# A change to a kernel

A Trainium2 kernel in raw Bass. Each change is traced through the code before it is run; then its result is given, and at the end why.

## The inputs

The reference program's inputs, by name, type and shape:

~~~text
x: float32 [128, 128, 256]
ctx_1024: float32 [128, 128, 256]
L0_attn_W_qkv: float32 [256, 768]
L0_attn_b_qkv: float32 [768]
L0_attn_W_proj: float32 [256, 256]
L0_attn_b_proj: float32 [256]
L0_xattn_Wi_w: float32 [8, 768]
L0_xattn_Wi_b: float32 [8]
L0_xattn_Wf_w: float32 [8, 768]
L0_xattn_Wf_b: float32 [8]
L0_xattn_gn_w: float32 [256]
L0_xattn_gn_b: float32 [256]
L0_ffn_W1: float32 [1024, 256]
L0_ffn_b1: float32 [1024]
L0_ffn_W2: float32 [256, 1024]
L0_ffn_b2: float32 [256]
L0_ffn_scale: float32 []
~~~

## The kernel

This version passes the check below. Parts that the changes do not touch are left out, as marked.

~~~python
from contextlib import ExitStack
import math
import numpy as np
import concourse.bass as bass
from concourse import mybir
F32 = mybir.dt.float32
BF16 = mybir.dt.bfloat16
F32R = mybir.dt.float32r
ACT = mybir.ActivationFunctionType
ALU = mybir.AluOpType
AX_X = mybir.AxisListType.X
P = 128
D = 256
S = 128
G = 4
N = G * S
KD = D // P
HID = 1024
KH = HID // P
HEADS = 8
HD = D // HEADS
R = 4
CB = 4
U = D // CB
# ... lines 25 to 28 left out
BIAS_ROW = R
# ... lines 30 to 34 left out
class Stage:
# ... lines 36 to 38 left out
    def on(self, it):
        return not isinstance(it, int) or self.first <= it <= self.last
class Counter:
    def __init__(self, handle, stage, per, base):
        self.h, self.stage, self.per, self.base = handle, stage, per, base
    def at(self, it, k):
        if isinstance(it, int) and it < self.stage.first:
            return self.base
        if isinstance(it, int) and it > self.stage.last:
            return self.base + self.stage.steps * self.per
        return it * self.per + (self.base + k - self.stage.first * self.per)
# ... lines 50 to 53 left out
        self.it, self.k = it, 0
# ... lines 55 to 71 left out
def build(nc, x, ctx_in, W_qkv, b_qkv, W_proj, b_proj, Wi_w, Wi_b, Wf_w, Wf_b, gn_w, gn_b,
          W1, b1, W2, b2, scale, out):
    NG = x.shape[0] // G
    LAST = NG + 1
    LOOPED = NG - 1 - FIRST_LOOPED
    COMING = Stage(-1, NG - 2)
    SELF = Stage(0, NG - 1)
    CROSS = Stage(1, NG)
    FFN = Stage(2, NG + 1)
    ctx = ExitStack()
    with ctx:
        def sb(name, shape, dt=F32):
            return ctx.enter_context(nc.sbuf_tensor(name, shape, dt))
# ... lines 85 to 87 left out
        def per_step(name, stage, per):
            c = Counter(sem(name), stage, per, 0 if stage is COMING else 1)
            if stage is not COMING:
                opened.append(c)
            return c
# ... lines 93 to 107 left out
        cvp = sb("cvp", [P, D])
        gnw_b = sb("gnw_b", [P, D])
        gnb_b = sb("gnb_b", [P, D])
        sc_b = sb("sc_b", [P, 1])
        b1c = sb("b1c", [P, KH])
        WgT = sb("WgT", [P, 4, 32])
        gbias = sb("gbias", [P, 1])
# ... lines 115 to 124 stand in the diff
        later = sb("later", [P, P], BF16)
        onehot = sb("onehot", [P, HEADS, 32])
        sel_i = sb("sel_i", [P, 32])
        sel_f = sb("sel_f", [P, 32])
        sel_nf = sb("sel_nf", [P, 32])
        ones = sb("ones", [P, P])
        lntau = sb("lntau", [P, 1])
        xin = sb("xin", [P, G, D])
        xn1 = sb("xn1", [P, G, D])
        xn1T = sb("xn1T", [P, KD, N])
        qT = sb("qT", [P, KD, N])
        rowterm = sb("rowterm", [P, G])
        sc = sb("sc", [P, N])
        band_a = sb("band_a", [P, N])
        band_b = sb("band_b", [P, N])
        y = sb("y", [P, N])
# ... lines 141 to 143 left out
        PT = sb("PT", [P, N])
        pxT = sb("pxT", [P, KD, N])
        x2 = sb("x2", [P, G, D])
        xn2 = sb("xn2", [P, G, D])
        xn2T = sb("xn2T", [P, KD, N])
        QKs = sb("QKs", [P, G, HEADS, P])
        ctxn = sb("ctxn", [P, G, D])
        ctxT = sb("ctxT", [P, KD, N])
# ... lines 152 to 164 left out
        em = sb("em", [P, P])
        emT = sb("emT", [P, 32])
# ... lines 167 to 174 left out
        hrs0 = sb("hrs0", [P, G * HEADS])
        htmp = sb("htmp", [P, G * HEADS])
        hrs = sb("hrs", [P, G * HEADS])
        Ng = sb("Ng", [P, G, D])
        x3 = xg
        xn3 = sb("xn3", [P, G, D])
# ... lines 181 to 190 stand in the diff
        ot = sb("ot", [P, G, D])
        stat = [sb(f"stat{i}", [P, G, 6]) for i in range(3)]
        mean = [sb(f"mean{i}", [P, G]) for i in range(3)]
        half_gap = [sb(f"half_gap{i}", [P, G]) for i in range(3)]
        ve = [sb(f"ve{i}", [P, G]) for i in range(3)]
        lv = [sb(f"lv{i}", [P, G]) for i in range(3)]
# ... lines 197 to 201 left out
        TAB = [bank("TA"), bank("TB")]
        UAB = [bank("UA"), bank("UB")]
        DD = bank("DD")
        QQ = bank("QQ")
        PV = bank("PV")
        GT = bank("GT")
        UP = UAB + [PV, TAB[1]]
        QKB = [TAB[0], QQ, GT, DD]
# ... lines 210 to 212 left out
        raw = hs_all[:, :, :].rearrange("p a b -> p (a b)")
# ... lines 214 to 224 left out
        RAWB = UAB + [PV, GT, DD, QQ] + UAB
# ... lines 226 to 230 left out
        s_idz = sem("ident_step")
        s_set_pe = sem("setup_pe")
        s_set_v = sem("setup_dve")
        s_pre_a = sem("first_log")
        raw_mm = sem("ffn_weights_turned")
        raw_hi = sem("ffn_weights_copied")
        raw_lo = sem("ffn_weights_rest")
        x_loaded = per_step("x_loaded", COMING, 16)
        ctx_loaded = per_step("ctx_loaded", SELF, 16)
# ... lines 240 to 245 stand in the diff
        xn2T_mm = per_step("xn2T_mm", CROSS, 2)
        qT_mm = per_step("qT_mm", COMING, 2)
        gate_mm = per_step("gate_mm", CROSS, 1)
        xn3T_mm = per_step("xn3T_mm", FFN, 2)
        score_mm = per_step("score_mm", SELF, 1)
        gram_mm = per_step("gram_mm", FFN, 1)
        up_mm = per_step("up_mm", FFN, KH)
# ... lines 253 to 256 left out
        em_mm = per_step("em_mm", CROSS, 1)
# ... lines 258 to 261 left out
        down_mm = per_step("down_mm", FFN, G)
        gT_mm = per_step("gT_mm", FFN, 1)
        adapt_mm = per_step("adapt_mm", FFN, G)
# ... lines 265 to 268 left out
        xn3T_ok = per_step("xn3T_ok", FFN, 2)
        xn3h_ok = per_step("xn3h_ok", FFN, 2)
        sc_ok = per_step("sc_ok", SELF, 1)
        QKs_ok = per_step("QKs_ok", CROSS, 8)
        h_ok = per_step("h_ok", FFN, KH)
# ... lines 274 to 280 left out
        HT_ok = per_step("HT_ok", CROSS, G)
        sq_ok = per_step("sq_ok", CROSS, G)
        gT_ok = per_step("gT_ok", FFN, 1)
        xf_ok = per_step("xf_ok", FFN, 1)
        hrs0_ok = per_step("hrs0_ok", CROSS, 1)
        rs0_ok = [per_step("rs0_ok0", COMING, 1), per_step("rs0_ok1", SELF, 1), per_step("rs0_ok2", CROSS, 1)]
        ve_ok = [per_step("ve_ok0", COMING, 1), per_step("ve_ok1", SELF, 1), per_step("ve_ok2", CROSS, 1)]
        xn_ok = [per_step("xn1_ok", COMING, 1), per_step("xn2_ok", SELF, 1), per_step("xn3_ok", CROSS, 1)]
        rowterm_ok = per_step("rowterm_ok", SELF, 1)
        hmean_ok = per_step("hmean_ok", SELF, 1)
# ... lines 291 to 297 stand in the diff
        parts_ok = per_step("parts_ok", CROSS, 1)
        md_ok = per_step("md_ok", CROSS, 1)
        emT_ok = per_step("emT_ok", CROSS, 1)
        zo_ok = per_step("zo_ok", FFN, 1)
        c_ok = per_step("c_ok", CROSS, 2 * G)
        x2_ok = per_step("x2_ok", SELF, G)
# ... lines 304 to 306 left out
        ot_ok = per_step("ot_ok", FFN, G)
# ... lines 308 to 311 left out
        v_chain = Chain(sem("dve_step"), 49)
# ... lines 313 to 316 left out
        row = lambda a: a.rearrange("(o n) -> o n", o=1).broadcast_to([P, a.shape[0]])
        def w1_turned(i):
            return RAWB[i][:, :].rearrange("p (r u c) -> p r u c", r=2, c=CB)
        def w1_parts(i):
            half = slice((i % 2) * 512, (i % 2) * 512 + 512)
            return [w[:, i // 2, half].rearrange("p (r c u) -> p r u c", r=2, c=CB) for w in (W1h, W1l)]
        block = ctx.enter_context(nc.Block())
        @block.sync
        def _(sp):
            def load(dst, src, signal=s_load):
                sp.dma_start(dst, src, allow_slow_non_contiguous=True).then_inc(signal, 16)
            sp.dma_start(xin[:, :, :], x_g[0]).then_inc(x_loaded.h, 16)
# ... lines 329 to 337 left out
            for c in range(CB):
                load(b1c[64 * (c % 2):64 * (c % 2) + 64, c // 2:KH:2],
                     b1.rearrange("(r u c) -> u r c", r=R, c=CB)[:, :, c])
            load(gnw_b[:, :], row(gn_w))
            load(gnb_b[:, :], row(gn_b))
            load(sc_b[:, :], row(scale))
            sp.wait_ge(s_zero, 1)
            for b in range(G):
                for t, w in enumerate((Wi_b, Wf_b)):
                    load(gbias[32 * b + 8 * t:32 * b + 8 * t + 8, 0:1], w.rearrange("(n o) -> n o", o=1), s_gbias)
            load(Ev[BIAS_ROW:BIAS_ROW + 1, :], b2.rearrange("(o n) -> o n", o=1), s_gbias)
# ... lines 349 to 356 stand in the diff
                    for b in range(G):
                        sp.dma_start(Ev[8 * b + r::32, r * U:(r + 1) * U],
                                     xn3[9 + 2 * r:10 + 2 * r, b, :].rearrange("o (c u) -> o c u", c=CB))\
# ... lines 360 to 366 stand in the diff
                if SELF.on(it):
                    sp.wait_ge(ctxT_mm.h, ctxT_mm.at(it, 0))
                    sp.wait_ge(vc_ok.h, vc_ok.at(it, 1))
                    sp.dma_start(ctxn[:, :, :], c_g[it]).then_inc(ctx_loaded.h, 16)
                if CROSS.on(it):
                    sp.wait_ge(parts_ok.h, parts_ok.at(it, 1))
# ... lines 373 to 378 stand in the diff
                    sp.dma_start(o_g[it - 2], ot[:, :, :]).then_inc(stored.h, 16)
            run(sp, step)
            sp.wait_ge(x_loaded.h, x_loaded.at(LAST, 0))
            sp.wait_ge(e_loaded.h, e_loaded.at(LAST, 0))
            sp.wait_ge(ctx_loaded.h, ctx_loaded.at(LAST, 0))
            sp.wait_ge(stored.h, stored.at(LAST + 1, 0))
        @block.gpsimd
        def _(pool):
            for c in opened:
                pool.sem_inc(c.h, 1)
            pool.memset(ident[:, :], 0.0).then_inc(s_idz, 1)
# ... lines 390 to 395 left out
            pool.memset(onehot[:, :, :], 0.0).then_inc(s_idz, 1)
            pool.wait_ge(s_idz, 2)
            pool.affine_select(out=ident[:, :], in_=ident[:, :], compare_op=ALU.not_equal, fill=1.0,
                               base=0, pattern=[[-1, P]], channel_multiplier=1).then_inc(s_ident, 1)
            for t, base, val in ((sel_i, 0, 1.0), (sel_f, -8, 1.0), (sel_nf, -8, -1.0)):
                v = t[:, :].rearrange("p (b h) -> p b h", b=G)
                pool.affine_select(out=v, in_=v, compare_op=ALU.not_equal, fill=val, base=base,
                                   pattern=[[-32, G], [-1, 8]], channel_multiplier=1)
            pool.affine_select(out=pick[0:32, :], in_=pick[0:32, :], compare_op=ALU.not_equal, fill=1.0,
                               base=0, pattern=[[-1, 32]], channel_multiplier=1)
            pool.affine_select(out=ident_h[:, :], in_=ident_h[:, :], compare_op=ALU.not_equal, fill=1.0,
                               base=0, pattern=[[-1, P]], channel_multiplier=1)
            pool.affine_select(out=later[:, :], in_=later[:, :], compare_op=ALU.is_ge, fill=-1e30,
                               base=0, pattern=[[1, P]], channel_multiplier=-1)
            pool.memset(onehot[:, 0:4, 0:1], 1.0)
# ... lines 411 to 429 stand in the diff
            def step(it):
                if CROSS.on(it):
                    pool.wait_ge(x2_ok.h, x2_ok.at(it, 0))
                    pool.wait_ge(xn_ok[2].h, xn_ok[2].at(it, 0))
                    pool.wait_ge(xf_ok.h, xf_ok.at(it, 1))
                    pool.wait_ge(xn3l_ok.h, xn3l_ok.at(it, 2))
                    pool.tensor_tensor(xg[:, :, :], x2[:, :, :], gnb_b[:, :].unsqueeze(1).broadcast_to([P, G, D]),
                                       ALU.add).then_inc(xg_ok.h, 1)
                if SELF.on(it):
# ... lines 439 to 441 left out
                    pool.tensor_tensor(x2[:, :, :], xin[:, :, :], cvp[:, :].unsqueeze(1).broadcast_to([P, G, D]),
                                       ALU.add).then_inc(xb_ok.h, 1)
                if CROSS.on(it):
                    pool.wait_ge(hmean_ok.h, hmean_ok.at(it, 0))
                    pool.wait_ge(pv_mm.h, pv_mm.at(it, 0))
                    pool.tensor_tensor(vc[:, :, :].rearrange("p b (h d) -> p (b h) d", h=HEADS),
                                       ctxn[:, :, :].rearrange("p b (h d) -> p (b h) d", h=HEADS),
                                       hmean[:, :].unsqueeze(2).broadcast_to([P, G * HEADS, HD]),
                                       ALU.subtract).then_inc(vc_ok.h, 1)
                    for b in range(G):
                        pool.wait_ge(HT_ok.h, HT_ok.at(it, b + 1))
                        pool.tensor_tensor(Ng[:, b, :], HT[:, b % 2, 0:D], gnw_b[:, :], ALU.mult)\
# ... lines 454 to 456 left out
        def _(act):
# ... lines 458 to 491 left out
            act.wait_ge(s_set_v, V_BIAS)
            evac_qT(-1, 0)
            evac_qT(-1, 1)
            def step(it):
                a.start(it)
                if FFN.on(it):
                    for c in range(KD):
# ... lines 499 to 501 left out
                        act.activation(xn3T[:, c, :], (QQ, DD)[c][:, :], ACT.Copy).then_inc(xn3T_ok.h, 1)
# ... lines 503 to 507 left out
                if SELF.on(it):
                    act.wait_ge(score_mm.h, score_mm.at(it, 1))
                    act.wait_ge(rowterm_ok.h, rowterm_ok.at(it, 1))
                    for b in range(G):
                        ins = act.activation(sc[:, b * S:(b + 1) * S], TAB[0][:, b * S:(b + 1) * S], ACT.Identity,
# ... lines 513 to 519 left out
                if CROSS.on(it):
# ... lines 521 to 525 left out
                if FFN.on(it):
                    act.preload_act_table(ACT.Gelu)
                def keep_qk(t):
# ... lines 529 to 531 left out
                    for r in range(4):
                        act.activation(QKs[:, 2 * t:2 * t + 2, r::4, :],
                                       QKB[r][:, :].rearrange("p (b f i) -> p b f i", b=2, f=2), ACT.Copy)\
                            .then_inc(QKs_ok.h, 1)
                for i, hc in enumerate(ORDER):
                    if i == 4 and CROSS.on(it):
                        keep_qk(0)
                        keep_qk(1)
                    if FFN.on(it):
                        act.wait_ge(up_mm.h, up_mm.at(it, i + 1))
                        act.activation(hs_all[:, hc, :], UP[i % 4][:, :], ACT.Gelu, bias=b1c[:, hc:hc + 1])\
                            .then_inc(h_ok.h, 1)
                if FFN.on(it) and CROSS.on(it):
# ... lines 545 to 563 left out
                def exps():
                    act.wait_ge(y_ok.h, y_ok.at(it, 1))
                    for b in range(G):
                        ins = act.activation(y[:, b * S:(b + 1) * S], y[:, b * S:(b + 1) * S], ACT.Exp,
# ... lines 568 to 575 left out
                cross, own, coming = CROSS.on(it), SELF.on(it), COMING.on(it)
                if cross:
                    act.wait_ge(md_ok.h, md_ok.at(it, 1))
                    act.activation(em[0:32, :], em[0:32, :], ACT.Exp, scale=-1.0, bias=lntau[0:32, :])\
# ... lines 580 to 586 left out
                if cross:
# ... lines 588 to 593 left out
                if cross:
# ... lines 595 to 599 left out
                if cross:
# ... lines 601 to 609 left out
                if cross:
# ... lines 611 to 623 left out
                if cross:
# ... lines 625 to 634 left out
        def _(dve):
            v = v_chain
            setup = [0]
            def done(ins):
                setup[0] += 1
                ins.then_inc(s_set_v, 1)
                dve.wait_ge(s_set_v, setup[0])
# ... lines 642 to 646 left out
            def ln_moments(i, link):
                even, odd = stat[i][:, :, 0:3], stat[i][:, :, 3:6]
                dve.tensor_tensor(mean[i][:, :], even[:, :, 1], odd[:, :, 1], ALU.add)
                dve.tensor_tensor(half_gap[i][:, :], even[:, :, 1], odd[:, :, 1], ALU.subtract)
                link(dve.tensor_tensor(ve[i][:, :], even[:, :, 2], odd[:, :, 2], ALU.add))
                dve.tensor_scalar(mean[i][:, :], mean[i][:, :], 0.5, None, ALU.mult)
                dve.tensor_scalar(ve[i][:, :], ve[i][:, :], 1.0 / D, EPS, ALU.mult, ALU.add)
                link(dve.scalar_tensor_tensor(half_gap[i][:, :], half_gap[i][:, :], 0.25, half_gap[i][:, :],
                                              ALU.mult, ALU.mult))
                dve.tensor_tensor(ve[i][:, :], ve[i][:, :], half_gap[i][:, :], ALU.add).then_inc(ve_ok[i].h, 1)
            def ln_scale(i, link):
                link(dve.tensor_tensor(nt[i][:, :], rs0[i][:, :], rs0[i][:, :], ALU.mult))
                link(dve.tensor_tensor(nt[i][:, :], nt[i][:, :], ve[i][:, :], ALU.mult))
                link(dve.tensor_scalar(nt[i][:, :], nt[i][:, :], -0.5, 1.5, ALU.mult, ALU.add))
                link(dve.tensor_tensor(rs[i][:, :], nt[i][:, :], rs0[i][:, :], ALU.mult))
            def ln_apply(i, X, Xn):
                for b in range(G):
                    src, dst = X[:, b, :], Xn[:, b, :]
                    if i == 2:
                        src = src.rearrange("p (u c) -> p c u", c=CB)
                        dst = dst.rearrange("p (c u) -> p c u", c=CB)
                    ins = dve.tensor_scalar(dst, src, mean[i][:, b:b + 1], rs[i][:, b:b + 1], ALU.subtract, ALU.mult)
                ins.then_inc(xn_ok[i].h, 1)
            dve.wait_ge(x_loaded.h, 16)
            ln_stats(0, xin, done)
            dve.wait_ge(rs0_ok[0].h, 1)
            ln_scale(0, done)
            ln_apply(0, xin, xn1)
            dve.wait_ge(s_load_a, 16 * LOADS_A)
            done(dve.tensor_copy(bB, bcol[:, 2:6].rearrange("p (w k) -> p w k", w=2).unsqueeze(3)
                                 .broadcast_to([P, 2, KD, P])))
            done(dve.tensor_tensor(wgn[0:16, 0:D], wg3[:, D:2 * D], wg3[:, 2 * D:3 * D], ALU.add))
            n = 0
            for w in range(3):
                n += 1
                dve.wait_ge(s_set_pe, n)
                done(dve.tensor_copy(wT[:, w, :, :].rearrange("p k d -> p (k d)"), TAB[w % 2][:, :]))
            for k in range(KD):
                n += 1
                dve.wait_ge(s_set_pe, n)
                done(dve.tensor_copy(A_w[:, k, :], UAB[k][:, 0:D]))
            for k in range(KD):
                n += 1
                dve.wait_ge(s_set_pe, n)
                done(dve.tensor_copy(Wvp[:, k, :], UAB[k][:, 0:D]))
            n += 1
            dve.wait_ge(s_set_pe, n)
            done(dve.tensor_scalar(wrow[:, :], DD[:, 0:D], SCALE, None, ALU.mult))
            done(dve.tensor_tensor(cvp[:, :], DD[:, D:2 * D], bp_b, ALU.add))
            done(dve.tensor_copy(cq[:, :], QQ[:, 0:KD]))
            done(dve.tensor_scalar(c0[:, :], QQ[:, KD:KD + 1], SCALE, None, ALU.mult))
            dve.wait_ge(s_load, 16 * LOADS)
# ... lines 699 to 707 stand in the diff
            done(dve.tensor_copy(pick[64:96, :], pick[0:32, :]))
            done(dve.memset(parts[96:99, 0, :], 1.0))
            done(dve.tensor_copy(moving[0:96, :, :], pick[:, :].unsqueeze(2).broadcast_to([96, G * HEADS, P])))
            def value_means(it, link):
                dve.wait_ge(ctx_loaded.h, ctx_loaded.at(it, 16))
                dve.wait_ge(vc_ok.h, vc_ok.at(it, 1))
                link(dve.tensor_reduce(hmean[:, :], ctxn[:, :, :].rearrange("p b (h d) -> p (b h) d", h=HEADS),
                                       AX_X, ALU.add))
                dve.tensor_scalar(hmean[:, :], hmean[:, :], 1.0 / HD, None, ALU.mult).then_inc(hmean_ok.h, 1)
            def row_terms(it, link):
                for b in range(G):
                    product = (sc, band_a)[b // 2][:, (b % 2) * D:(b % 2) * D + D]
                    ins = dve.tensor_tensor_reduce(product, xn1[:, b, :], wrow[:, :], 1.0, 0.0, ALU.mult, ALU.add,
                                                   rowterm[:, b:b + 1])
                link(ins)
                dve.tensor_scalar(rowterm[:, :], rowterm[:, :], c0[:, 0:1], None, ALU.add).then_inc(rowterm_ok.h, 1)
            assert setup[0] == SETUP_V, setup[0]
            def step(it):
                coming, own, cross, ffn = COMING.on(it), SELF.on(it), CROSS.on(it), FFN.on(it)
                v.start(it)
                link = lambda ins: v.link(dve, ins)
                if ffn:
# ... lines 730 to 738 stand in the diff
                    dve.tensor_copy(Zo[:, :, :].rearrange("p k (b x) -> p k b x", b=G)[:, :, :, 0:R],
                                    tokens[:, :, :, 10:10 + 2 * R:2]).then_inc(zo_ok.h, 1)
                    for c in range(KD):
                        dve.wait_ge(xn3h_ok.h, xn3h_ok.at(it, c + 1))
                        dve.tensor_tensor(xn3l[:, c, :], xn3T[:, c, :], xn3h[:, c, :].bitcast(F32), ALU.subtract)\
                           .then_inc(xn3l_ok.h, 1)
                if own:
# ... lines 746 to 757 stand in the diff
                    dve.wait_ge(lnsig_ok.h, lnsig_ok.at(it, 1))
                    link(dve.scalar_tensor_tensor(lsig[:, :], gate[:, :], 0.0, gabs[:, :], ALU.min, ALU.subtract))
                    dve.tensor_tensor_scan(csum[:, :], ones[:, :], lsig[:, :], 0.0, ALU.mult, ALU.add)\
                       .then_inc(csum_ok.h, 1)
                if own:
                    dve.wait_ge(sc_ok.h, sc_ok.at(it, 1))
                    band_lo = v.mark(dve.tensor_scalar(band_a[:, :], sc[:, :], BANDS[0], 0.3, ALU.is_ge, ALU.mult))
                    band_hi = v.mark(dve.tensor_scalar(band_b[:, :], sc[:, :], BANDS[3], None, ALU.is_gt))
                if cross:
# ... lines 767 to 772 left out
                if cross:
# ... lines 774 to 777 left out
                if own:
                    dve.wait_ge(v.h, v.upto(band_hi))
                    band_hi = v.mark(dve.scalar_tensor_tensor(band_b[:, :], sc[:, :], BANDS[2], band_b[:, :],
                                                              ALU.is_gt, ALU.add))
                if cross:
                    dve.wait_ge(v.h, v.upto(run_max))
                    dve.wait_ge(em_mm.h, em_mm.at(it, 0))
                    arg = v.mark(dve.tensor_tensor(em[0:32, :], am[:, 1, :], acs[:, P:2 * P], ALU.add))
                if own:
                    dve.wait_ge(v.h, v.upto(band_hi))
                    band = v.mark(dve.scalar_tensor_tensor(band_a[:, :], band_b[:, :], 0.5, band_a[:, :],
                                                           ALU.mult, ALU.add))
                if cross:
                    dve.wait_ge(v.h, v.upto(arg))
                    neg = v.mark(dve.tensor_scalar(am[:, 1, :], am[:, 1, :], -1.0, None, ALU.mult))
                    dve.tensor_scalar(em[0:32, :], em[0:32, :], -25.0, None, ALU.max).then_inc(md_ok.h, 1)
                if own:
                    dve.wait_ge(v.h, v.upto(band))
                    scores = v.mark(dve.scalar_tensor_tensor(y[:, :], band_a[:, :], 0.1, sc[:, :], ALU.max, ALU.mult))
                if cross:
# ... lines 798 to 800 left out
                if own:
                    dve.wait_ge(v.h, v.upto(scores))
                    top = v.mark(dve.tensor_reduce(nmx[:, :], y[:, :].rearrange("p (b t) -> p b t", b=G), AX_X,
                                                   ALU.max))
                if cross:
                    dve.wait_ge(v.h, v.upto(hi))
                    rest = v.mark(dve.tensor_tensor(amr[:, :, :], am[:, :, :], parts[0:32, :, :], ALU.subtract))
                if own:
                    dve.wait_ge(v.h, v.upto(top))
                    dve.tensor_scalar(nmx[:, :], nmx[:, :], -1.0, None, ALU.mult).then_inc(y_ok.h, 1)
# ... lines 811 to 815 left out
                if cross:
# ... lines 817 to 820 left out
                       .then_inc(parts_ok.h, 1)
                def o_out(b):
                    dve.wait_ge(adapt_mm.h, adapt_mm.at(it, b + 1))
                    if b == 0:
                        dve.wait_ge(xf_ok.h, xf_ok.at(it, 1))
                    dve.tensor_tensor(ot[:, b, :], OB[b][:, 0:D], ot[:, b, :], ALU.add).then_inc(ot_ok.h, 1)
# ... lines 827 to 836 stand in the diff
                    dve.wait_ge(QKs_ok.h, QKs_ok.at(it, 4 * (b // 2) + 4))
                    dve.wait_ge(pv_mm.h, pv_mm.at(it, max(b - 1, 0)))
                    dve.tensor_tensor(C[:, b % 2, 4 * hf:4 * hf + 4, :].rearrange("p h i -> p (h i)"), dx[hf],
                                      QKs[:, b, 4 * hf:4 * hf + 4, :].rearrange("p h i -> p (h i)"), ALU.mult)\
# ... lines 841 to 846 stand in the diff
                                                  emT[:, 8 * b:8 * b + 8].rearrange("p (e g) -> p e g", e=2),
                                                  ALU.mult, ALU.max))
                    dve.tensor_tensor(cd, cd, sums, ALU.max)
                    dve.wait_ge(sq_ok.h, sq_ok.at(it, b + 1))
                    dve.tensor_reduce(v32[:, 8 * b:8 * b + 8], sq[:, :].rearrange("p (h d) -> p h d", h=HEADS),
                                      AX_X, ALU.add).then_inc(hred_ok.h, 1)
                def add_x2(b):
# ... lines 854 to 856 left out
                    dve.scalar_tensor_tensor(x2[:, b, :], TAB[b // 2][:, (b % 2) * D:(b % 2) * D + D],
                                             rinv[:, b:b + 1], x2[:, b, :], ALU.mult, ALU.add).then_inc(x2_ok.h, 1)
# ... lines 859 to 861 left out
                    ln_apply(0, xin, xn1)
                if coming:
                    dve.wait_ge(x_loaded.h, x_loaded.at(it, 16))
                    ln_stats(0, xin, link)
                if own:
                    value_means(it, link)
# ... lines 868 to 884 stand in the diff
                if ffn:
                    o_out(0)
                if cross:
                    head_sums(1)
                if own:
                    dve.wait_ge(probs_ok.h, probs_ok.at(it, 1))
                    link(dve.reciprocal(rinv[:, :], psums[:, :]))
                if cross:
# ... lines 893 to 896 left out
                if cross:
# ... lines 898 to 901 left out
                if cross:
                    head_sums(3)
                    dve.wait_ge(hred_ok.h, hred_ok.at(it, G))
                    link(dve.tensor_scalar(cden[:, :], cden[:, :], TAU * 1e-6, CLAMP, ALU.add, ALU.min))
                    link(dve.scalar_tensor_tensor(cden[:, :], cden[:, :], EPS, cden[:, :], ALU.mult, ALU.mult))
                    dve.scalar_tensor_tensor(harg[:, :], v32[:, :], 1.0 / HD, cden[:, :], ALU.mult, ALU.add)\
# ... lines 908 to 911 left out
                if cross:
                    dve.wait_ge(hrs0_ok.h, hrs0_ok.at(it, 1))
                    link(dve.tensor_tensor(hrs[:, :], hrs0[:, :], hrs0[:, :], ALU.mult))
                    link(dve.tensor_tensor(hrs[:, :], hrs[:, :], harg[:, :], ALU.mult))
                    link(dve.tensor_scalar(hrs[:, :], hrs[:, :], -0.5, 1.5, ALU.mult, ALU.add))
                    link(dve.tensor_tensor(hrs[:, :], hrs[:, :], hrs0[:, :], ALU.mult))
                    dve.wait_ge(ng_ok.h, ng_ok.at(it, G))
                    heads = Ng[:, :, :].rearrange("p b (h d) -> p (b h) d", h=HEADS)
                    normed = v.mark(dve.tensor_tensor(heads, heads, hrs[:, :].unsqueeze(2).broadcast_to(
                        [P, G * HEADS, HD]), ALU.mult))
                    dve.wait_ge(xg_ok.h, xg_ok.at(it, 1))
                    dve.wait_ge(v.h, v.upto(normed))
                    dve.tensor_tensor(x3[:, :, :], Ng[:, :, :], xg[:, :, :], ALU.add).then_inc(x3_ok.h, 1)
# ... lines 925 to 929 left out
                if ffn:
                    o_out(1)
                if cross:
# ... lines 933 to 936 left out
                    dve.wait_ge(ev_loaded.h, ev_loaded.at(it, R * G * 16))
                    ln_apply(2, x3, xn3)
# ... lines 939 to 945 left out
                if ffn:
# ... lines 947 to 952 left out
        def _(pe):
            def transposes(it, src, banks, mm, waits, chunks=range(KD)):
                for w, k in waits:
                    pe.wait_ge(w.h, w.at(it, k))
                for c in chunks:
                    for b in range(G):
                        ins = pe.transpose(banks[c][:, b * S:(b + 1) * S], src[:, b, c * P:(c + 1) * P], ident[:, :])
# ... lines 960 to 1014 left out
            def turn_w1():
                pe.wait_ge(s_load, 16 * LOADS)
                pe.wait_ge(s_set_v, SETUP_V)
                for i in range(4):
                    for q in range(4):
                        for c in range(2):
                            ins = pe.matmul(RAWB[i][U * c:U * c + U, q * P:(q + 1) * P],
                                            w1n[i % 2][:, q, 2 * (i // 2) + c::CB], ident[:, :],
                                            start=True, stop=True)
                    ins.then_inc(raw_mm, 1)
            def turn_w2(i):
                if i >= 2:
                    pe.wait_ge(raw_lo, i - 1)
                for kk in range(2):
                    for oc in range(KD):
                        for c in range(2):
                            ins = pe.matmul(RAWB[4 + i][U * c:U * c + U, kk * D + oc * P:kk * D + oc * P + P],
                                            w2n[oc][:, i * D + 2 * kk + c:(i + 1) * D:CB], ident[:, :],
                                            start=True, stop=True)
                ins.then_inc(raw_mm, 1)
            def step(it):
                coming, own, cross, ffn = COMING.on(it), SELF.on(it), CROSS.on(it), FFN.on(it)
                pe.wait_ge(emT_ok.h, emT_ok.at(it, 0))
                pe.wait_ge(gT_ok.h, gT_ok.at(it, 0))
                pe.wait_ge(ctxT_ok.h, ctxT_ok.at(it, 0))
# ... lines 1040 to 1046 stand in the diff
                            ins = pe.matmul(GT[32 * b:32 * b + 32, 0:S], WgT[:, k, :], src[:, k % 2, b * S:(b + 1) * S],
                                            start=(k == 0), stop=(k == 3))
                    ins.then_inc(gate_mm.h, 1)
                def score(b):
                    for k in range(KD):
                        ins = pe.matmul(TAB[0][:, b * S:(b + 1) * S], qT[:, k, b * S:(b + 1) * S],
                                        xn1T[:, k, b * S:(b + 1) * S], start=(k == 0), stop=(k == 1))
                    return ins
                if ffn:
                    transposes(it, xn3, [QQ, DD], xn3T_mm, [(xn_ok[2], 0)])
                if own:
                    for b in range(G):
                        ins = score(b)
                    ins.then_inc(score_mm.h, 1)
                if isinstance(it, int) and it == 0:
                    turn_w1()
                    turn_w2(0)
                    turn_w2(1)
# ... lines 1065 to 1073 stand in the diff
                    if i == 0:
                        pe.wait_ge(ot_ok.h, ot_ok.at(it, 0))
                        pe.wait_ge(xn3h_ok.h, xn3h_ok.at(it, 2))
                    elif i == 1:
                        pe.wait_ge(HT_ok.h, HT_ok.at(it, 0))
                    elif i >= 4:
                        pe.wait_ge(h_ok.h, h_ok.at(it, i - 3))
                    for w, xt in ((W1h, xn3h), (W1l, xn3h), (W1h, xn3l)):
                        for k in range(KD):
                            if i == 0 and xt is xn3l:
                                pe.wait_ge(xn3l_ok.h, xn3l_ok.at(it, k + 1))
# ... lines 1085 to 1101 stand in the diff
                        pe.wait_ge(QKs_ok.h, QKs_ok.at(it, 4))
                    for b in range(2):
                        tok = slice((2 * t + b) * S, (2 * t + b + 1) * S)
                        for f in range(2):
                            for r in range(4):
                                lane = slice(32 * r, 32 * r + 32)
                                ins = pe.matmul(QKB[r][:, (2 * b + f) * P:(2 * b + f + 1) * P],
                                                ctxT[lane, f, tok], xn2T[lane, f, tok], start=True, stop=True)
                    ins.then_inc(qk_mm.h, 1)
                for i in range(4):
                    if ffn:
                        up(i)
                    if i == 0 and cross:
                        turn_xn2(it)
                    elif i == 1 and cross:
                        gates()
                if ffn:
                    up_adapter(0)
                if cross:
# ... lines 1121 to 1124 left out
                for i in range(4, KH):
                    if ffn:
                        up(i)
                    if cross and i in (4, 6):
                        qk(i // 2 - 2)
                if ffn:
                    up_adapter(1)
                def down(b):
# ... lines 1133 to 1136 left out
                    for i, k in enumerate(ORDER):
                        if b == 0 and i >= 4:
                            pe.wait_ge(h_ok.h, h_ok.at(it, i + 1))
                        elif b == 0 and i == 0:
                            pe.wait_ge(h_ok.h, h_ok.at(it, 5))
                        ins = pe.matmul(OB[b][:, 0:D], hs_all[:, k, b * S:(b + 1) * S], W2f[:, k, :],
                                        start=(i == 0), stop=(i == KH - 1))
# ... lines 1144 to 1155 stand in the diff
                        pe.wait_ge(gT_ok.h, gT_ok.at(it, 1))
                        pe.wait_ge(ev_loaded.h, ev_loaded.at(it, R * G * 16))
                    pe.matmul(OB[b][:, 0:D], gT[:, b * S:(b + 1) * S], Ev[:, :], start=False, stop=True,
                              skip_group_check=True).then_inc(adapt_mm.h, 1)
                def decay(b, hf):
                    k = 2 * b + hf
                    pe.wait_ge(dexp_ok.h, dexp_ok.at(it, max(k - 1, 0)))
                    if k == 0:
                        pe.wait_ge(QKs_ok.h, QKs_ok.at(it, 8))
# ... lines 1165 to 1169 left out
                    ins = pe.matmul(DB[hf][:, :], ident_h[:, :], later[:, :].unsqueeze(1).broadcast_to([P, 4, P]),
# ... lines 1171 to 1188 left out
                    ins.then_inc(pv_mm.h, 1)
                def turn_h(b):
                    pe.wait_ge(HS_ok.h, HS_ok.at(it, b + 1))
                    for k in range(3):
                        ins = pe.transpose(PB[b % 2][:, k * P:(k + 1) * P], HS[:, b % 2, k * P:(k + 1) * P], ident[:, :])
                    ins.then_inc(ht_mm.h, 1)
# ... lines 1195 to 1200 stand in the diff
                    for b in range(G):
                        ins = pe.transpose(TAB[1][:, b * S:(b + 1) * S], y[:, b * S:(b + 1) * S], ident[:, :])
                    ins.then_inc(PT_mm.h, 1)
                def mix(m):
                    pe.wait_ge(PT_ok.h, PT_ok.at(it, 1))
                    for b in range(G):
                        ins = pe.matmul(TAB[m][:, b * S:(b + 1) * S], xn1[:, b, m * P:(m + 1) * P],
                                        PT[:, b * S:(b + 1) * S], start=True, stop=True)
                    ins.then_inc(px_mm.h, 1)
                def values(b):
                    pe.wait_ge(px_ok.h, px_ok.at(it, 2))
                    for k in range(KD):
                        ins = pe.matmul(TAB[b // 2][:, (b % 2) * D:(b % 2) * D + D], pxT[:, k, b * S:(b + 1) * S],
                                        Wvp[:, k, :], start=(k == 0), stop=(k == 1))
                    if b % 2 == 1:
                        ins.then_inc(wv_mm.h, 1)
                if cross:
                    decay(0, 0)
# ... lines 1219 to 1232 stand in the diff
                    turn_h(0)
                    decay(2, 0)
                if ffn:
                    adapt(0)
                if cross:
                    pv(1)
# ... lines 1239 to 1241 left out
                if cross:
# ... lines 1243 to 1245 left out
                if cross:
# ... lines 1247 to 1251 left out
                if cross:
# ... lines 1253 to 1255 left out
                if cross:
# ... lines 1257 to 1265 left out
                if cross:
                    turn_h(3)
                if ffn:
# ... lines 1269 to 1274 left out
                if ffn:
# ... lines 1276 to 1281 left out
                    project_q(it, 1, 1)
                if ffn:
                    down(3)
                    adapt(3)
            run(pe, step)
LOADS_A = 6
# ... lines 1288 to 1294 stand in the diff
    nc = bacc.Bacc("TRN2", target_bir_lowering=False, num_devices=1)
    names = ["x", "ctx_1024", "L0_attn_W_qkv", "L0_attn_b_qkv", "L0_attn_W_proj", "L0_attn_b_proj",
             "L0_xattn_Wi_w", "L0_xattn_Wi_b", "L0_xattn_Wf_w", "L0_xattn_Wf_b", "L0_xattn_gn_w",
             "L0_xattn_gn_b", "L0_ffn_W1", "L0_ffn_b1", "L0_ffn_W2", "L0_ffn_b2", "L0_ffn_scale"]
    arrays, args = {}, []
    for name in names:
# ... lines 1301 to 1309 left out
~~~

## The check

Each version is built for the chip and then run in the instruction-level simulator with its race detector on. The run must end, and the outputs must be finite and agree with the reference within bounds. A version can fail by a data race, a semaphore race, a deadlock, NaN or inf, wrong values, a read of memory that it has not written, or a refusal by the build. The simulator fills memory that was never written with NaN and refuses most reads of bytes that still belong to an earlier tile.

## Change 1, to the kernel above

~~~diff
--- before.py
+++ after.py
@@ -115,10 +115,6 @@
         W1h = sb("W1h", [P, KD, HID], F32R)
         W1l = sb("W1l", [P, KD, HID], F32R)
         W2f = sb("W2f", [P, KH, D])
-        own_t = sb("own_t", [P, 2 * G])
-        own_g = sb("own_g", [P, G])
-        sel_t = sb("sel_t", [P, 2 * G, R])
-        sel_g = sb("sel_g", [P, G, CB * R])
         bias_row = sb("bias_row", [P, 1])
         pick = sb("pick", [96, 32], BF16)
         ident_h = sb("ident_h", [P, P], BF16)
@@ -181,10 +177,11 @@
         xn3T = sb("xn3T", [P, KD, N])
         xn3h = sb("xn3h", [P, KD, N], F32R)
         xn3l = sb("xn3l", [P, KD, N], F32R)
-        Z = sb("Z", [P, KD, R, 32])
-        Zo = sb("Zo", [P, KD, 32])
-        E = sb("E", [P, P])
-        T = sb("T", [P, 2, N])
+        Z = sb("Z", [P, KD, G, 32])
+        tok = sb("tok", [P, S])
+        Zo = sb("Zo", [P, KD, 40 * G])
+        E = sb("E", [P, 2, P])
+        T = sb("T", [P, N])
         Ev = sb("Ev", [P, D])
         gT = sb("gT", [P, N])
         hs_all = sb("hs_all", [P, KH, N])
@@ -240,6 +237,7 @@
         e_loaded = per_step("e_loaded", CROSS, 16)
         ev_loaded = per_step("ev_loaded", FFN, R * G * 16)
         stored = per_step("stored", FFN, 16)
+        t_loaded = per_step("t_loaded", FFN, G * 16)
         moving_loaded = per_step("moving_loaded", CROSS, 3 * 16)
         xn1T_mm = per_step("xn1T_mm", COMING, 2)
         ctxT_mm = per_step("ctxT_mm", SELF, 2)
@@ -291,7 +289,7 @@
         gate_ok = per_step("gate_ok", CROSS, 1)
         z_ok = per_step("z_ok", FFN, 1)
         xn3l_ok = per_step("xn3l_ok", FFN, 2)
-        t_ok = per_step("t_ok", FFN, 2)
+        t_ok = per_step("t_ok", FFN, 1)
         y_ok = per_step("y_ok", SELF, 1)
         csum_ok = per_step("csum_ok", CROSS, 1)
         acs_ok = per_step("acs_ok", CROSS, 1)
@@ -349,8 +347,14 @@
             def e_rows(it):
                 sp.wait_ge(up_mm.h, up_mm.at(it, KH))
                 sp.wait_ge(xn_ok[2].h, xn_ok[2].at(it, 1))
-                sp.dma_start(E[0::4, :], xn3[1:2 * R:2, :, :].rearrange("r b (j c) -> r (b j) c", j=2))\
+                sp.dma_start(E[0::8, :, :], xn3[1:2 * R:2, :, :].rearrange("r b (j c) -> r b j c", j=2))\
                   .then_inc(e_loaded.h, 16)
+            def t_rows(it):
+                sp.wait_ge(t_ok.h, t_ok.at(it, 1))
+                sp.wait_ge(up_mm.h, up_mm.at(it, 0))
+                for b in range(G):
+                    sp.dma_start(T[8 * b::32, b * S:(b + 1) * S], tok[32 * b:32 * b + R, :])\
+                      .then_inc(t_loaded.h, 16)
             def ev_rows(it):
                 sp.wait_ge(adapt_mm.h, adapt_mm.at(it, 0))
                 for r in range(R):
@@ -360,7 +364,7 @@
                           .then_inc(ev_loaded.h, 16)
             def step(it):
                 if FFN.on(it):
-                    ev_rows(it)
+                    t_rows(it)
                 if COMING.on(it):
                     sp.wait_ge(xb_ok.h, xb_ok.at(it, 1))
                     sp.dma_start(xin[:, :, :], x_g[it + 1]).then_inc(x_loaded.h, 16)
@@ -373,6 +377,9 @@
                     for i in range(3):
                         sp.dma_start(moving[96 + i:97 + i, :, :], parts[32 * i:32 * i + 32, 1, :])\
                           .then_inc(moving_loaded.h, 16)
+                if FFN.on(it):
+                    ev_rows(it)
+                if CROSS.on(it):
                     e_rows(it)
                 if FFN.on(it):
                     sp.wait_ge(ot_ok.h, ot_ok.at(it, G))
@@ -411,19 +418,11 @@
             pool.memset(onehot[:, 4:8, 1:2], 1.0)
             pool.memset(ones[:, :], 1.0)
             pool.memset(lntau[:, :], LN_TAU)
-            pool.memset(bias_row[:, :], 0.0)
-            pool.memset(sel_t[:, :, :], 0.0)
-            pool.memset(sel_g[:, :, :], 0.0).then_inc(s_idz, 1)
+            pool.memset(bias_row[:, :], 0.0).then_inc(s_idz, 1)
             pool.wait_ge(s_idz, 3)
             pool.affine_select(out=bias_row[:, :], in_=bias_row[:, :], compare_op=ALU.not_equal, fill=1.0,
                                base=-BIAS_ROW, pattern=[[-1, 1]], channel_multiplier=1)
-            v = sel_t[:, :, :].rearrange("p (j b) r -> p j b r", j=2)
-            pool.affine_select(out=v, in_=v, compare_op=ALU.not_equal, fill=1.0, base=0,
-                               pattern=[[-4, 2], [-8, G], [-32, R]], channel_multiplier=1)
-            v = sel_g[:, :, :].rearrange("p b (c r) -> p b c r", c=CB)
-            pool.affine_select(out=v, in_=v, compare_op=ALU.not_equal, fill=1.0, base=0,
-                               pattern=[[-8, G], [-32, CB], [-1, R]], channel_multiplier=1)
-            for t in (WgT, Z, Zo, E, Ev, em):
+            for t in (WgT, Z, Zo, E, T, Ev, em):
                 pool.memset(t[tuple([slice(None)] * len(t.shape))], 0.0)
             pool.memset(gbias[:, :], 0.0).then_inc(s_zero, 1)
             pool.wait_ge(s_set_v, V_BIAS)
@@ -699,9 +698,6 @@
             n += 1
             dve.wait_ge(s_set_pe, n)
             dve.wait_ge(s_zero, 1)
-            done(dve.tensor_reduce(own_t[:, :], sel_t[:, :, :], AX_X, ALU.add))
-            done(dve.tensor_reduce(own_g[:, :], sel_g[:, :, :], AX_X, ALU.add))
-            done(dve.tensor_scalar(own_g[:, :], own_g[:, :], sc_b[:, 0:1], bias_row[:, 0:1], ALU.mult, ALU.add))
             dve.wait_ge(s_gbias, 16 * (2 * G + 1))
             done(dve.tensor_copy(WgT[:, :, 0:16], PV[:, 0:64].rearrange("p (k n) -> p k n", k=4)))
             done(dve.tensor_copy(pick[32:64, :], pick[0:32, :]))
@@ -730,9 +726,7 @@
                     dve.wait_ge(xn3T_ok.h, xn3T_ok.at(it, 2))
                     tokens = xn3T[:, :, :].rearrange("p k (b s) -> p k b s", b=G)
                     for k in range(KD):
-                        ins = dve.tensor_scalar(Z[:, k, :, 0:32:4].rearrange("p r (b j) -> p r b j", j=2),
-                                                tokens[:, k, :, 2:2 + 2 * R:2].rearrange("p b r -> p r b")
-                                                .unsqueeze(3).broadcast_to([P, R, G, 2]),
+                        ins = dve.tensor_scalar(Z[:, k, :, 0:R], tokens[:, k, :, 2:2 + 2 * R:2],
                                                 sc_b[:, 0:1], None, ALU.mult)
                     ins.then_inc(z_ok.h, 1)
                     dve.wait_ge(gT_mm.h, gT_mm.at(it, 0))
@@ -746,12 +740,8 @@
                     row_terms(it, link)
                 if ffn:
                     dve.wait_ge(gram_mm.h, gram_mm.at(it, 1))
-                    dve.wait_ge(up_mm.h, up_mm.at(it, 0))
-                    for j in range(2):
-                        dve.tensor_tensor(T[:, j, :].rearrange("p (b s) -> p b s", b=G),
-                                          GT[:, :].rearrange("p (b s) -> p b s", b=G),
-                                          own_t[:, G * j:G * j + G].unsqueeze(2).broadcast_to([P, G, S]),
-                                          ALU.mult).then_inc(t_ok.h, 1)
+                    dve.wait_ge(t_loaded.h, t_loaded.at(it, 0))
+                    dve.tensor_copy(tok[:, :], GT[:, 0:S]).then_inc(t_ok.h, 1)
                 if cross:
                     dve.wait_ge(gate_mm.h, gate_mm.at(it, 1))
                     dve.tensor_scalar(gate[:, :], GT[:, 0:P], gbias[:, 0:1], None, ALU.add).then_inc(gate_ok.h, 1)
@@ -827,10 +817,8 @@
                 def gT_copy():
                     dve.wait_ge(gT_mm.h, gT_mm.at(it, 1))
                     dve.wait_ge(adapt_mm.h, adapt_mm.at(it, 0))
-                    dve.scalar_tensor_tensor(gT[:, :].rearrange("p (b s) -> p b s", b=G),
-                                             GT[:, :].rearrange("p (b s) -> p b s", b=G), bias_row[:, 0:1],
-                                             own_g[:, :].unsqueeze(2).broadcast_to([P, G, S]),
-                                             ALU.add, ALU.mult).then_inc(gT_ok.h, 1)
+                    dve.tensor_scalar(gT[:, :], GT[:, :], sc_b[:, 0:1], bias_row[:, 0:1], ALU.mult, ALU.add)\
+                       .then_inc(gT_ok.h, 1)
                 def weigh_qk(b, hf):
                     k = 2 * b + hf
                     dve.wait_ge(dexp_ok.h, dexp_ok.at(it, k + 1))
@@ -841,6 +829,7 @@
                         .then_inc(c_ok.h, 1)
                 def head_sums(b):
                     dve.wait_ge(HT_ok.h, HT_ok.at(it, b + 1))
+                    dve.wait_ge(emT_ok.h, emT_ok.at(it, 1))
                     cd = cden[:, 8 * b:8 * b + 8].rearrange("p (e g) -> p e g", e=2)
                     sums = HT[:, b % 2, D:D + P].rearrange("p (g e) -> p e g", g=4)[:, 0:2, :]
                     link(dve.scalar_tensor_tensor(cd, sums, -1.0,
@@ -868,17 +857,16 @@
                 if cross:
                     weigh_qk(0, 0)
                     weigh_qk(0, 1)
-                    dve.wait_ge(em_mm.h, em_mm.at(it, 1))
-                    dve.tensor_copy(emT[:, :], GT[:, 0:32]).then_inc(emT_ok.h, 1)
+                if ffn:
+                    gT_copy()
                 if coming:
                     dve.wait_ge(rs0_ok[0].h, rs0_ok[0].at(it, 1))
                     ln_scale(0, link)
                 if cross:
                     weigh_qk(1, 0)
-                if ffn:
-                    gT_copy()
-                if cross:
                     weigh_qk(1, 1)
+                    dve.wait_ge(em_mm.h, em_mm.at(it, 1))
+                    dve.tensor_copy(emT[:, :], GT[:, 0:32]).then_inc(emT_ok.h, 1)
                     head_sums(0)
                     weigh_qk(2, 0)
                     weigh_qk(2, 1)
@@ -1040,7 +1028,7 @@
                 pe.wait_ge(qT_ok.h, qT_ok.at(it, 0))
                 def gates():
                     pe.wait_ge(xn2T_ok.h, xn2T_ok.at(it, 2))
-                    pe.wait_ge(t_ok.h, t_ok.at(it, 2))
+                    pe.wait_ge(t_ok.h, t_ok.at(it, 1))
                     for k in range(4):
                         src = xn2T if k < 2 else ctxT
                         for b in range(G):
@@ -1065,9 +1053,9 @@
                 if ffn:
                     pe.wait_ge(z_ok.h, z_ok.at(it, 1))
                     for k in range(KD):
-                        for r in range(R):
-                            ins = pe.matmul(GT[32 * r:32 * r + 32, :], Z[:, k, r, :], xn3T[:, k, :],
-                                            start=(k == 0), stop=(k == 1))
+                        for b in range(G):
+                            ins = pe.matmul(GT[32 * b:32 * b + 32, 0:S], Z[:, k, b, :],
+                                            xn3T[:, k, b * S:(b + 1) * S], start=(k == 0), stop=(k == 1))
                     ins.then_inc(gram_mm.h, 1)
                 def up(i):
                     hc = ORDER[i]
@@ -1085,17 +1073,17 @@
                             pe.matmul(UP[i % 4][:, :], w[:, k, hc * P:(hc + 1) * P], xt[:, k, :],
                                       start=(w is W1h and xt is xn3h and k == 0), stop=False)
                 def up_adapter(j):
-                    pe.wait_ge(t_ok.h, t_ok.at(it, j + 1))
                     if j == 0:
+                        pe.wait_ge(t_loaded.h, t_loaded.at(it, G * 16))
                         pe.wait_ge(e_loaded.h, e_loaded.at(it, 0))
                     for r in range(R):
-                        pe.matmul(UP[r][:, :], E[32 * r:32 * r + 32, :], T[32 * r:32 * r + 32, j, :],
+                        pe.matmul(UP[r][:, :], E[32 * r:32 * r + 32, j, :], T[32 * r:32 * r + 32, :],
                                   start=False, stop=True).then_inc(up_mm.h, 1)
                 def qk(t):
                     if t == 0:
                         pe.wait_ge(sc_ok.h, sc_ok.at(it, 1))
                         pe.wait_ge(xn3h_ok.h, xn3h_ok.at(it, 2))
-                        pe.wait_ge(t_ok.h, t_ok.at(it, 2))
+                        pe.wait_ge(t_ok.h, t_ok.at(it, 1))
                         pe.wait_ge(acs_ok.h, acs_ok.at(it, 1))
                         pe.wait_ge(gate_ok.h, gate_ok.at(it, 1))
                     else:
@@ -1144,12 +1132,14 @@
                     ins.then_inc(down_mm.h, 1)
                 def low_rank():
                     pe.wait_ge(zo_ok.h, zo_ok.at(it, 1))
-                    pe.wait_ge(emT_ok.h, emT_ok.at(it, 1))
+                    pe.wait_ge(QKs_ok.h, QKs_ok.at(it, 8))
                     pe.wait_ge(h_ok.h, h_ok.at(it, KH))
-                    for k in range(KD):
-                        for c in range(CB):
-                            ins = pe.matmul(GT[32 * c:32 * c + 32, :], Zo[:, k, :], hs_all[:, KD * c + k, :],
-                                            start=(k == 0), stop=(k == 1))
+                    for b in range(G):
+                        tok_b = slice(b * S, (b + 1) * S)
+                        for k in range(KD):
+                            for c in range(CB):
+                                ins = pe.matmul(GT[32 * c:32 * c + 32, tok_b], Zo[:, k, 32 * b:32 * b + 32],
+                                                hs_all[:, KD * c + k, tok_b], start=(k == 0), stop=(k == 1))
                     ins.then_inc(gT_mm.h, 1)
                 def adapt(b):
                     if b == 0:
@@ -1195,6 +1185,7 @@
                 def turn_em():
                     pe.wait_ge(em_ok.h, em_ok.at(it, 1))
                     pe.wait_ge(QKs_ok.h, QKs_ok.at(it, 8))
+                    pe.wait_ge(gT_ok.h, gT_ok.at(it, 1))
                     pe.transpose(GT[:, 0:P], em[:, :], ident[:, :]).then_inc(em_mm.h, 1)
                 def turn_probs():
                     pe.wait_ge(probs_ok.h, probs_ok.at(it, 1))
@@ -1219,14 +1210,12 @@
                     decay(0, 1)
                 if ffn:
                     down(0)
-                if cross:
-                    turn_em()
+                    low_rank()
+                if cross:
                     decay(1, 0)
-                if ffn:
-                    low_rank()
-                if cross:
                     pv(0)
                     decay(1, 1)
+                    turn_em()
                 if own:
                     turn_probs()
                 if cross:
@@ -1288,7 +1277,7 @@
 LOADS = 2 * KD + CB + 3
 V_WT = 7 + 2 + 1
 V_BIAS = V_WT + 2 + 2 + 2 + 4
-SETUP_V = V_BIAS + 3 + 1 + 2 + 1 + 1
+SETUP_V = V_BIAS + 1 + 2 + 1 + 1
 def kernel(**inputs):
     import concourse.bacc as bacc
     from concourse.bass_utils import run_bass_kernel_spmd
~~~

### Trace

1. The hunks, in order.
 - SBUF declarations: `own_t`, `own_g`, `sel_t`, `sel_g` go. `Z` becomes [P,KD,G,32], `tok` [P,S] is new, `Zo` becomes [P,KD,160], `E` [P,2,P], `T` [P,N].
 - Semaphores: `t_loaded` is new (FFN, 64 a step); `t_ok` drops from 2 to 1 a step.
 - SP: `e_rows` has a new stride, `t_rows` is new, and `ev_rows` moves behind the `moving` loads.
 - Pool: the third `s_idz` increment sits on `bias_row`; `T` is zeroed.
 - DVE: three setup operations go; `Z`, `tok`, `gT_copy` and the `emT` copy change or move; `head_sums` gains a wait.
 - PE: `gates`, gram, `up_adapter`, `qk`, `low_rank`, `turn_em` and their order change.
 - `SETUP_V` changes.

2. Space and setup counts. Per partition, `T` loses 2048 bytes, `E` gains 512, `Zo` gains 1024, `tok` adds 512 and the masks free 432. The net is 432 bytes less. The operations under `done` after `V_BIAS` are the WgT copy, two pick copies, the parts memset and the moving copy. That is five, and `1 + 2 + 1 + 1` is five. The Pool wait for `s_idz` 3 is met by the ident, onehot and bias_row increments.

3. Is `bias_row` still ordered for the DVE? It is selected on Pool before the `s_zero` increment, and `dve.wait_ge(s_zero, 1)` remains. `sc_b` is covered by `s_load` at 16*LOADS, with LOADS = 4+4+3 = 11. Both scalars are [P,1] fp32, so they have the same dtype, as the Trainium skill on Vector scalar operands requires of two pointer scalars.

4. Gram layout. `Z[:, k, :, 0:R]` and `tokens[:, k, :, 2:2 + 2 * R:2]` are both [P,4,4]. For k=0, b=0..3 the matmul writes `GT[32b:32b+32, 0:128]` with start, and k=1 adds. Could the start for b=1 clear the bits of b=0? The Trainium skill on PSUM says the cleared region is bank × 32-partition quadrant. Each b has its own quadrant, so no. All 128 rows are written, so the copy into `tok` reads nothing unset. Row 32b+r holds token r of sequence b.

5. `t_rows`. For b=0, `T[0::32, 0:128]` takes `tok[0:4, :]`. For b=3, `T[24::32, 384:512]` takes `tok[96:100, :]`. Row 32r+8b therefore holds token r in the columns of b. The rest of `T` must be zero, and `for t in (WgT, Z, Zo, E, T, Ev, em)` does that before `s_zero`, on which SP waited in its setup.

6. `E[0::8, :, :]` covers 16 partitions. The source order r, b, j, c puts (r,b) on partition 8(4r+b) = 32r+8b, matching `T`. Element counts are 16·256 on both sides. The passing code already gives `dma_start` sides of unequal rank, for instance [32,128] against (4,8,128), and j with c is one contiguous run. `up_adapter(j)` multiplies `E[32r:32r+32, j, :]` by `T[32r:32r+32, :]`: column j selects the half that rows 4j apart selected before.

7. `t_loaded` by number. The base is 1 and FFN starts at it=2. The DVE waits for at(2,0)=1 before writing `tok`, SP issues four DMAs, and PE waits for 1+64=65. At it=3 the DVE waits for 65, so `tok` is not overwritten while a DMA reads it. Could the wait pass on a partial count? The Trainium skill on DMA warns of two in-flight DMAs sharing a semaphore, but only the full sum of all four is awaited here, and no later set starts before it. `T` itself is guarded by `up_mm.at(it, 0)`, meaning every adapter matmul of the last step.

8. Can SP's new order hang? `t_rows(it)` waits for `t_ok`, which needs xn3T, z and gram, none of which needs an SP transfer of this step. The later `parts_ok` wait needs PE to pass `up_adapter(0)`, whose `t_loaded` comes first on SP. `ev_rows` follows `parts_ok`; its users are `adapt(0)` and `ln_apply(2, ...)`, both after parts. `e_rows` waits for `xn_ok[2].at(it, 1)`, which needs `ev_loaded`, and `ev_rows` is issued before it. At LAST, `ev_rows` has no parts wait in front. No cycle appears.

9. `gates` overwrites GT after `t_ok.at(it, 1)`. At it=1 that is the base, 1. `qk(0)` writes GT as `QKB[2]` after `t_ok`, `gate_ok` and `acs_ok`.

10. `low_rank` layout. The view "(b x)" has x=40, so the tokens of b sit at columns 40b..40b+3. The slice 32b..32b+31 holds them at offset 8b+r: b=1 has 40 in 32..63, b=2 has 80 in 64..95, b=3 has 120 in 96..127. No other sequence falls inside. The output row is 32c+8b+r, the row of `Ev`. The result is zero outside its own sequence, so the mask of `own_g` is reproduced.

11. Accumulation in `low_rank`. For b=0 all k and c finish before b=1 starts. The start of b=1 clears the bits of b=0 in that quadrant but leaves its finished data. All 128×512 of GT is written. Row 4 is zero, so `gT_copy` gives 0·scale + 1 there, the b2 row; the other rows get GT·scale.

12. GT hand-over. `low_rank` now waits for `QKs_ok.at(it, 8)`, so ACT has read GT. `gT_copy` waits for `gT_mm`, `turn_em` waits for `gT_ok.at(it, 1)` (1 at it=1), and the `emT` copy waits for `em_mm`. The next gram is held by `emT_ok.at(it, 0)` at the step start. Could another user take GT after `turn_em`? The `OB`, `DB` and `PB` lists are left out; printed lines show no such write.

13. PE against DVE order. PE runs decay(0,0), decay(0,1), down(0), low_rank, decay(1,0), pv(0), decay(1,1), turn_em. The DVE runs weigh(0,0), weigh(0,1), gT_copy, ln_scale, weigh(1,0), weigh(1,1), emT, head_sums(0). weigh(0,1) needs two decay exponentials, gT_copy needs low_rank, weigh(1,1) needs decay(1,1) and emT needs turn_em. turn_em needs only gT_copy, em_ok and QKs_ok, so the two sequences advance. `head_sums` reads `emT` right after its copy; the skill says the DVE drain does not make that safe, and the added `emT_ok.at(it, 1)` wait does.

14. Linked operations in the DVE step are unchanged in number, so the chain constant 49 still holds: the removed products and `gT_copy` carried no link.

15. The riskiest new access is `turn_em` overwriting GT after `low_rank`, closed by the `gT_ok` wait; next is the reuse of `tok`, closed by `t_loaded.at(it, 0)`. The remaining doubt lies in the omitted bank lists and in the builder's treatment of the four-dimension source in `e_rows`. The forecast is that this version passes.

Verdict before the run: it passes the check (chance of passing: 83 in 100).

### Result

The version passed the check. It also gave the right result on a Trainium2 chip.

## Why change 1 passed

A near version failed with a data race:

~~~text
RaceCondition: Single-core race (core 0)
READ(emT) without proper synchronization with prior op WRITE(emT) which is DVE instruction #156, but this READ is only synchronized with DVE instructions through #153.
Prior Instruction I-1543 : DVE TensorCopy wait:S[em_mm]>=2 out=[dt.float32@emT_set:[[32, 128], [1, 32]]] in=[dt.float32@GT_set:[[512, 128], [1, 32]]]  update:S[emT_ok]++1
[cut]
~~~

From that version to this one:

~~~diff
--- before.py
+++ after.py
@@ -830,4 +830,5 @@
                 def head_sums(b):
                     dve.wait_ge(HT_ok.h, HT_ok.at(it, b + 1))
+                    dve.wait_ge(emT_ok.h, emT_ok.at(it, 1))
                     cd = cden[:, 8 * b:8 * b + 8].rearrange("p (e g) -> p e g", e=2)
                     sums = HT[:, b % 2, D:D + P].rearrange("p (g e) -> p e g", g=4)[:, 0:2, :]
~~~

The change moves the `emT` copy directly in front of `head_sums(0)` on the Vector queue. `head_sums` reads `emT[:, 8 * b:8 * b + 8]`, and its wait on `HT_ok` says nothing about that copy: `turn_em` and the copy now come late, and `low_rank` no longer waits for `emT_ok.at(it, 1)`. The added `dve.wait_ge(emT_ok.h, emT_ok.at(it, 1))` makes the read wait for the copy's own increment.

The near version lacks only that line. Its message names the pair: I-1543, the `TensorCopy` from GT into `emT` that raises `emT_ok`, is DVE instruction #156, while the read is ordered only through #153. Its `em_mm` wait for 2 is `at(1, 1)`, the first CROSS step.

The rule comes from the message and from the Trainium skill's Vector engine page: program order and the DRAIN do not make a same-engine read-after-write safe.

In the earlier kernel the copy stood ahead of `ln_scale(0, link)`, `weigh_qk(1, 0)` and `weigh_qk(1, 1)`. Its `low_rank`, ahead of `pv(0)` on PE, waited for `emT_ok`. The linked waits in `ln_scale`, or that PE chain through `HT_ok`, likely covered the read; part of the chain is left out.

The other open place, GT passing from `low_rank` to `turn_em`, is kept by `pe.wait_ge(gT_ok.h, gT_ok.at(it, 1))`.

The trace in hindsight. The forecast was right. Step 13 decided it: it sets the `emT` copy beside `head_sums(0)`, says that the drain does not protect the read, and closes it with the `emT_ok.at(it, 1)` wait. The near version's race confirms exactly that. Step 15 ranked `turn_em` over GT as the riskiest access and left this one out of its ranking.

The recount agrees: 432 bytes less per partition, five setup operations after `V_BIAS`, 11 loads, `t_loaded` at 1 and then 65, token columns 40, 80 and 120.

Step 12 rested on the omitted `OB`, `DB` and `PB` lists. The result settles that doubt, and step 15's about the four-dimension source in `e_rows`.

To carry over. When a reordering puts a Vector write directly before a Vector read of the same buffer, find the semaphore wait that covers that write. Check also whether a removed wait on another engine used to supply that order.
